# A change to a kernel

A Trainium2 kernel in Tile for eight cores. Each change is traced through the code before it is run; then its result is given, and at the end why.

## The inputs

From the reference program:

~~~python
kernel_name = 'mk_cond_resid_d4_seqx_r4_a94a6c'
~~~

The reference program's inputs, by name, type and shape, before any split over the cores:

~~~text
x: bfloat16 [4, 512, 256]
cond_8: bfloat16 [4, 8]
L0_cond_skill_gate: bfloat16 [8, 256, 1024]
L0_cond_skill_up: bfloat16 [8, 256, 1024]
L0_cond_skill_down: bfloat16 [8, 1024, 256]
L0_cond_shared_gate: bfloat16 [256, 1024]
L0_cond_shared_up: bfloat16 [256, 1024]
L0_cond_shared_down: bfloat16 [1024, 256]
L1_cond_W_up: bfloat16 [8, 512, 256]
L1_cond_b_up: bfloat16 [8, 512]
L1_cond_W_gate: bfloat16 [8, 512, 256]
L1_cond_b_gate: bfloat16 [8, 512]
L1_cond_W_down: bfloat16 [8, 256, 512]
L1_cond_b_down: bfloat16 [8, 256]
L2_cond_weight: bfloat16 [8, 256, 256]
L2_cond_mask: bfloat16 [256, 256]
L2_cond_bias: bfloat16 [256]
L3_cond_W_base: bfloat16 [256, 256]
L3_cond_b_base: bfloat16 [256]
L3_cond_As: bfloat16 [8, 16, 256]
L3_cond_Bs: bfloat16 [8, 256, 16]
~~~

## The kernel

This version passes the check below.

~~~python
import concourse.bass as bass
import concourse.tile as tile
from concourse import mybir
from concourse.libnrt import PhysicalAddress, get_dma_mask_from_physical, logical_to_physical_core_id
from concourse.masks import make_identity
BF16 = mybir.dt.bfloat16
F32 = mybir.dt.float32
U32 = mybir.dt.uint32
ACT = mybir.ActivationFunctionType
ALU = mybir.AluOpType
ENG = mybir.EngineType
P = 128
def input_shard_spec():
    return {
        "x": (("core_a", "core_b"), "hbm", None),
        "cond_8": (("core_a", "core_b"), None),
    }
def kernel(tc, ins, outs):
    nc = tc.nc
    out = outs[0]
    x = ins["x"]
    cond = ins["cond_8"]
    out_rows = out[:, :, :].rearrange("b (h t p) d -> t p (b h) d", h=2, t=2, p=P)
    with (
        tc.tile_pool(name="const", bufs=1) as cp,
        tc.tile_pool(name="wts", bufs=1) as wp,
        tc.tile_pool(name="work", bufs=4) as kp,
        tc.tile_pool(name="psgu", bufs=4, space=bass.MemoryType.PSUM) as pgu,
        tc.tile_pool(name="psacc", bufs=1, space=bass.MemoryType.PSUM) as pacc,
        tc.tile_pool(name="psmisc", bufs=3, space=bass.MemoryType.PSUM) as pm,
    ):
        every = [cp.tile([P, 8, 256], BF16, name=f"every{t}") for t in range(2)]
        mine = [cp.tile([P, 256], BF16, name=f"mine{t}") for t in range(2)]
        ident = cp.tile([P, P], BF16, name="ident")
        warm = cp.tile([P, P], BF16, name="warm")
        nc.vector.memset(warm[:], 0.0)
        make_identity(nc, ident[:])
        pick = cp.tile([P, 8], F32, name="pick")
        nc.gpsimd.memset(pick[:], 1.0)
        nc.gpsimd.affine_select(out=pick[:], in_=pick[:], compare_op=ALU.is_ge, fill=0.0, base=0, pattern=[[-16, 8]], channel_multiplier=1)
        nc.gpsimd.affine_select(out=pick[:], in_=pick[:], compare_op=ALU.is_ge, fill=0.0, base=15, pattern=[[16, 8]], channel_multiplier=-1)
        with tc.manual_schedule(engines={ENG.PE, ENG.DVE, ENG.Activation, ENG.SP}):
            xs = cp.tile([P, 2, 256], BF16, name="xs")
            nc.sync.dma_start(out=xs[:], in_=x[0, :, :].rearrange("(t p) d -> p t d", p=P))
            cbc = cp.tile([P, 8], BF16, name="cbc")
            def view(src, e):
                if e is None:
                    return src[:, :].rearrange("(k p) i -> p k i", p=P)
                return src[bass.ds(e, 1), :, :].rearrange("e (k p) i -> p (e k) i", p=P)
            def load(dst, a):
                nc.sync.dma_start(out=dst, in_=a)
            W = []
            for m in range(3):
                W.append((wp.tile([P, 2, 1024], BF16, name=f"wg{m}"), wp.tile([P, 2, 1024], BF16, name=f"wu{m}"), wp.tile([P, 8, 256], BF16, name=f"wd{m}")))
            def load_mlp(m, e, srcs, lo, hi):
                g, u, d = W[m]
                sg, su, sd = srcs
                load(g[:, :, lo * P:hi * P], view(sg, e)[:, :, lo * P:hi * P])
                load(u[:, :, lo * P:hi * P], view(su, e)[:, :, lo * P:hi * P])
                load(d[:, lo:hi], view(sd, e)[:, lo:hi])
            def load_gu(m, e, srcs, lo, hi):
                for j in range(2):
                    load(W[m][j][:, :, lo * P:hi * P], view(srcs[j], e)[:, :, lo * P:hi * P])
            shared = (ins["L0_cond_shared_gate"], ins["L0_cond_shared_up"], ins["L0_cond_shared_down"])
            skill = (ins["L0_cond_skill_gate"], ins["L0_cond_skill_up"], ins["L0_cond_skill_down"])
            load_gu(0, None, shared, 0, 2)
            load(cbc[:], cond[0:1, :].to_broadcast([P, 8]))
            load(W[0][2][:, 0:2], view(shared[2], None)[:, 0:2])
            for lo, hi in ((2, 5), (5, 8)):
                load_mlp(0, None, shared, lo, hi)
            dum = cp.tile([P, 2], F32, name="dum")
            nc.scalar.activation(out=dum[:], in_=warm[:, 0:2], func=ACT.Gelu_apprx_tanh)
            pw0 = pgu.tile([P, 2, 2, P], F32, name="gu")
            def warm_up(n):
                for _ in range(n):
                    nc.tensor.matmul(pw0[:, 0, 0], lhsT=warm[:], rhs=warm[:], start=True, stop=True)
            warm_up(18)
            xT = cp.tile([P, 2, 256], BF16, name="xT")
            for k in range(2):
                pt = pm.tile([P, 256], BF16, name="pm")
                for t in range(2):
                    nc.tensor.transpose(pt[:, t * P:(t + 1) * P], xs[:, t, k * P:(k + 1) * P], ident[:])
                if k == 0:
                    nc.vector.tensor_copy(out=xT[:, k], in_=pt[:])
                else:
                    nc.scalar.activation(out=xT[:, k], in_=pt[:], func=ACT.Copy)
            warm_up(3)
            cf = cp.tile([P, 8], F32, name="cf")
            nc.vector.tensor_copy(out=cf[:], in_=cbc[:])
            top = cp.tile([P, 8], F32, name="top")
            idx = cp.tile([P, 8], U32, name="idx")
            nc.vector.max(out=top[:], in_=cf[:])
            nc.vector.max_index(out=idx[:], in_max=top[:], in_values=cf[:])
            wx = cp.tile([P, 2], F32, name="wx")
            dl = cp.tile([P, 2], F32, name="dl")
            nc.vector.tensor_tensor(out=dl[:, 0:1], in0=top[:, 0:1], in1=top[:, 1:2], op=ALU.subtract)
            nc.scalar.activation(out=dl[:, 1:2], in_=dl[:, 0:1], func=ACT.Tanh, scale=0.5)
            nc.vector.tensor_scalar(out=wx[:, 0:1], in0=dl[:, 1:2], scalar1=0.5, scalar2=0.5, op0=ALU.mult, op1=ALU.add)
            nc.vector.tensor_scalar(out=wx[:, 1:2], in0=dl[:, 1:2], scalar1=-0.5, scalar2=0.5, op0=ALU.mult, op1=ALU.add)
            e1 = nc.sync.value_load(idx[0:1, 0:1], min_val=0, max_val=7)
            e2 = nc.sync.value_load(idx[0:1, 1:2], min_val=0, max_val=7)
            w2 = wp.tile([P, 8, 2, 256], BF16, name="w2")
            def load_w2(q):
                load(w2[:, 2 * q:2 * q + 2], ins["L2_cond_weight"][2 * q:2 * q + 2, :, :].rearrange("g (k p) t -> p g k t", p=P))
            load_gu(1, e1, skill, 0, 4)
            load(W[1][2][:], view(skill[2], e1))
            load_gu(1, e1, skill, 4, 8)
            load_w2(0)
            load_w2(1)
            brow = wp.tile([12, P], BF16, name="brow")
            load(brow[0:4, :], ins["L1_cond_b_up"][bass.ds(e1, 1), :].rearrange("e (k p) -> (e k) p", p=P))
            load(brow[4:8, :], ins["L1_cond_b_gate"][bass.ds(e1, 1), :].rearrange("e (k p) -> (e k) p", p=P))
            load_gu(2, e2, skill, 0, 4)
            load(brow[8:10, :], ins["L1_cond_b_down"][bass.ds(e1, 1), :].rearrange("e (k p) -> (e k) p", p=P))
            load(brow[10:12, :], ins["L2_cond_bias"][:].rearrange("(k p) -> k p", p=P))
            Bl = wp.tile([P, 8, 2, 16], BF16, name="Bl")
            load(Bl[:].rearrange("p e j r -> p e (j r)"), ins["L3_cond_Bs"][:, :, :].rearrange("e (p j) r -> p e (j r)", j=2))
            Bs = wp.tile([P, 2, 8, 16], BF16, name="Bs")
            nc.gpsimd.tensor_copy(out=Bs[:].rearrange("p j e r -> p e j r"), in_=Bl[:])
            load(W[2][2][:, 0:4], view(skill[2], e2)[:, 0:4])
            wb = wp.tile([P, 2, 256], BF16, name="wb")
            load(wb[:], view(ins["L3_cond_W_base"], None))
            for k in range(2):
                nc.gpsimd.tensor_tensor(out=wb[:, k, k * P:(k + 1) * P], in0=wb[:, k, k * P:(k + 1) * P], in1=ident[:], op=ALU.add)
            As = wp.tile([P, 256], BF16, name="As")
            load(As[:], ins["L3_cond_As"][:, :, :].rearrange("e r c -> (e r) c"))
            load_w2(2)
            load_gu(2, e2, skill, 4, 6)
            load_w2(3)
            load_gu(2, e2, skill, 6, 8)
            for i in (4, 6):
                load(W[2][2][:, i:i + 2], view(skill[2], e2)[:, i:i + 2])
            wup = wp.tile([P, 4, 256], BF16, name="wup")
            load(wup[:], view(ins["L1_cond_W_up"], e1))
            mk = wp.tile([P, 2, 256], BF16, name="mk")
            load(mk[:], view(ins["L2_cond_mask"], None))
            wgt = wp.tile([P, 4, 256], BF16, name="wgt")
            for h in range(2):
                load(wgt[:, 2 * h:2 * h + 2], view(ins["L1_cond_W_gate"], e1)[:, 2 * h:2 * h + 2])
            wdn = wp.tile([P, 2, 512], BF16, name="wdn")
            load(wdn[:], view(ins["L1_cond_W_down"], e1))
            b3 = wp.tile([P, 256], BF16, name="b3")
            load(b3[:], ins["L3_cond_b_base"][:].rearrange("(o d) -> o d", o=1).to_broadcast([P, 256]))
            pid = nc.sync.partition_id()
            for t in range(2):
                nc.gpsimd.memset(every[t][:], 0.0)
            acc = pacc.tile([P, 2, 256], F32, name="acc")
            wsc = [None, wx[:, 0:1], wx[:, 1:2]]
            tiles = [(m, i) for m in range(3) for i in range(8)]
            def gate_up(m, i):
                ps = pgu.tile([P, 2, 256], F32, name="gu")
                for j in range(2):
                    for k in range(2):
                        nc.tensor.matmul(ps[:, j], lhsT=W[m][j][:, k, i * P:(i + 1) * P], rhs=xT[:, k], start=(k == 0), stop=(k == 1))
                ge = kp.tile([P, 256], F32, name="ge")
                nc.scalar.activation(out=ge[:], in_=ps[:, 0], func=ACT.Gelu_apprx_tanh)
                hd = kp.tile([P, 256], BF16, name="hd")
                if m == 0:
                    nc.vector.tensor_tensor(out=hd[:], in0=ge[:], in1=ps[:, 1], op=ALU.mult)
                else:
                    nc.vector.scalar_tensor_tensor(out=hd[:], in0=ge[:], scalar=wsc[m], in1=ps[:, 1], op0=ALU.mult, op1=ALU.mult)
                return m, i, hd
            def down(m, i, hd):
                for k in range(2):
                    nc.tensor.matmul(acc[:, k], lhsT=W[m][2][:, i, k * P:(k + 1) * P], rhs=hd[:],
                                     start=(m, i, k) == (0, 0, 0), stop=(m, i, k) == (2, 7, 1), skip_group_check=True)
            wacc = cp.tile([P, 2, 256], F32, name="wacc")
            wacp = cp.tile([P, 2, 256], F32, name="wacp")
            w2b = cp.tile([P, 2, 256], BF16, name="w2b")
            def w_dve(g):
                if g == 0:
                    nc.vector.tensor_scalar(out=wacc[:], in0=w2[:, g], scalar1=cf[:, g:g + 1], scalar2=None, op0=ALU.mult)
                else:
                    nc.vector.scalar_tensor_tensor(out=wacc[:], in0=w2[:, g], scalar=cf[:, g:g + 1], in1=wacc[:], op0=ALU.mult, op1=ALU.add)
            def w_pool(g):
                if g == 3:
                    nc.scalar.activation(out=wacp[:], in_=w2[:, g], func=ACT.Copy, scale=cf[:, g:g + 1])
                else:
                    wy = kp.tile([P, 2, 256], F32, name="wy", bufs=2)
                    nc.scalar.activation(out=wy[:], in_=w2[:, g], func=ACT.Copy, scale=cf[:, g:g + 1])
                    nc.gpsimd.tensor_tensor(out=wacp[:], in0=wacp[:], in1=wy[:], op=ALU.add)
            def w_merge():
                nc.gpsimd.tensor_tensor(out=wacc[:], in0=wacc[:], in1=wacp[:], op=ALU.add)
            def w_mask():
                nc.gpsimd.tensor_tensor(out=w2b[:], in0=wacc[:], in1=mk[:], op=ALU.mult)
            BsT = cp.tile([P, 256], BF16, name="BsT")
            P3 = cp.tile([P, 2, 256], BF16, name="P3")
            c2 = cp.tile([P, 1], F32, name="c2")
            cpick = cp.tile([P, 8], F32, name="cpick")
            def p3_scale():
                nc.vector.scalar_tensor_tensor(out=cpick[:], in0=cf[:], scalar=2.0, in1=pick[:], op0=ALU.mult, op1=ALU.mult, accum_out=c2[:])
            def p3_lora():
                pbs = pm.tile([P, 256], BF16, name="pm")
                for j in range(2):
                    nc.tensor.transpose(pbs[:, j * P:(j + 1) * P], Bs[:, j].rearrange("p e r -> p (e r)"), ident[:])
                nc.vector.tensor_scalar(out=BsT[:], in0=pbs[:].rearrange("q (j p) -> q p j", j=2), scalar1=c2[:], scalar2=None, op0=ALU.mult)
            def p3_half(c):
                pp = pm.tile([P, 256], F32, name="pm")
                for o in range(2):
                    nc.tensor.matmul(pp[:, o * P:(o + 1) * P], lhsT=wb[:, o, c * P:(c + 1) * P], rhs=ident[:], start=(o == 0), stop=False, skip_group_check=True)
                nc.tensor.matmul(pp[:], lhsT=As[:, c * P:(c + 1) * P], rhs=BsT[:], start=False, stop=True, skip_group_check=True)
                if c == 0:
                    nc.vector.tensor_copy(out=P3[:, c], in_=pp[:])
                else:
                    nc.scalar.activation(out=P3[:, c], in_=pp[:], func=ACT.Copy)
            A = cp.tile([P, 2, 256], BF16, name="A")
            def a_half(t):
                pa = pm.tile([P, 256], F32, name="pm")
                for o in range(2):
                    nc.tensor.matmul(pa[:], lhsT=w2b[:, o, t * P:(t + 1) * P], rhs=P3[:, o], start=(o == 0), stop=(o == 1))
                nc.vector.tensor_tensor(out=A[:, t], in0=pa[:], in1=P3[:, t], op=ALU.add)
            WA = cp.tile([P, 4, 256], BF16, name="WA")
            def wa_quarter(h):
                pw = pm.tile([P, 256], F32, name="pm")
                for k in range(2):
                    nc.tensor.matmul(pw[:], lhsT=wdn[:, k, h * P:(h + 1) * P], rhs=A[:, k], start=(k == 0), stop=(k == 1))
                nc.scalar.activation(out=WA[:, h], in_=pw[:], func=ACT.Copy)
            uT = cp.tile([P, 2, 512], BF16, name="uT")
            gT = cp.tile([P, 2, 512], BF16, name="gT")
            def flip(dst, src, k, pool=pm, name="pm"):
                pt = pool.tile([P, 512], BF16, name=name)
                for h in range(4):
                    nc.tensor.transpose(pt[:, h * P:(h + 1) * P], src[:, h, k * P:(k + 1) * P], ident[:])
                def evac(eng):
                    if eng is nc.vector:
                        eng.tensor_copy(out=dst[:, k], in_=pt[:])
                    else:
                        eng.activation(out=dst[:, k], in_=pt[:], func=ACT.Copy)
                return evac
            bcol = cp.tile([P, 12], F32, name="bcol")
            bb16 = cp.tile([P, 2], BF16, name="bb16")
            bias = cp.tile([P, 256], F32, name="bias")
            def bias_cols():
                pb = pm.tile([P, 256], BF16, name="pm")
                nc.tensor.transpose(pb[:, 0:12], brow[:], ident[0:12, 0:12])
                nc.vector.tensor_copy(out=bcol[:], in_=pb[:, 0:12])
                nc.vector.tensor_copy(out=bb16[:], in_=bcol[:, 10:12])
            def bias_row():
                pbi = pgu.tile([P, 256], F32, name="gu")
                for o in range(2):
                    nc.tensor.matmul(pbi[:], lhsT=bb16[:, o:o + 1].to_broadcast([P, P]), rhs=P3[:, o], start=(o == 0), stop=(o == 1))
                return pbi
            def bias_out(pbi):
                nc.vector.tensor_tensor(out=bias[:], in0=pbi[:], in1=b3[:], op=ALU.add)
            side = {
                (1, 4): [lambda: w_dve(0)], (1, 6): [lambda: w_dve(1)], (1, 7): [lambda: w_pool(3)],
                (2, 0): [lambda: w_dve(2), p3_scale], (2, 1): [p3_lora], (2, 2): [lambda: w_dve(4), lambda: w_pool(5)], (2, 3): [lambda: p3_half(0)],
                (2, 4): [lambda: w_pool(7)], (2, 5): [lambda: w_dve(6), w_merge, lambda: p3_half(1)],
            }
            pend = []
            for tile_ in tiles:
                pend.append(gate_up(*tile_))
                for f in side.get(tile_, []):
                    f()
                if len(pend) > 2:
                    down(*pend.pop(0))
            flip(uT, wup, 0)(nc.vector)
            flip(uT, wup, 1)(nc.scalar)
            nc.scalar.activation(out=dum[:], in_=warm[:, 0:2], func=ACT.Silu)
            down(*pend.pop(0))
            down(*pend.pop(0))
            x1 = cp.tile([P, 2, 2, P], BF16, name="x1")
            x1b = cp.tile([P, 2, 2, P], BF16, name="x1b")
            def x1_of(t):
                nc.vector.tensor_tensor(out=x1[:, t], in0=acc[:, :, t * P:(t + 1) * P], in1=xT[:, :, t * P:(t + 1) * P], op=ALU.add)
            def x1b_of(t):
                for k in range(2):
                    nc.gpsimd.tensor_tensor(out=x1b[:, t, k], in0=x1[:, t, k], in1=bcol[:, 8 + k:9 + k].to_broadcast([P, P]), op=ALU.add)
            x1_of(0)
            bias_cols()
            gt = [flip(gT, wgt, k, pgu, "gu") for k in range(2)]
            gt[0](nc.vector)
            x1_of(1)
            gt[1](nc.vector)
            w_mask()
            x1b_of(0)
            x1b_of(1)
            def proj(ww, t, hs, n):
                ps = pgu.tile([P, n, P], F32, name="gu")
                for a, h in enumerate(hs):
                    for k in range(2):
                        nc.tensor.matmul(ps[:, a], lhsT=ww[:, k, h * P:(h + 1) * P], rhs=x1[:, t, k], start=(k == 0), stop=(k == 1))
                return [(t, h, ps[:, a]) for a, h in enumerate(hs)]
            si = {}
            hid = {}
            def silu(todo):
                for t, h, ps in todo:
                    si[t, h] = kp.tile([P, P], F32, name="si")
                    nc.scalar.activation(out=si[t, h][:], in_=ps, func=ACT.Silu, bias=bcol[:, h:h + 1])
            def gated(todo):
                for t, h, ps in todo:
                    hid[t, h] = kp.tile([P, P], BF16, name="hh", bufs=8)
                    nc.vector.scalar_tensor_tensor(out=hid[t, h][:], in0=ps, scalar=bcol[:, 4 + h:5 + h], in1=si[t, h][:], op0=ALU.add, op1=ALU.mult)
            def final(t, cols):
                po = [pm.tile([P, 256], F32, name="pm") for _ in cols]
                for p, c in zip(po, cols):
                    for k in range(2):
                        nc.tensor.matmul(p[:, c], lhsT=x1b[:, t, k], rhs=A[:, k, c], start=(k == 0), stop=False)
                for p, c in zip(po, cols):
                    for h in range(4):
                        nc.tensor.matmul(p[:, c], lhsT=hid[t, h][:], rhs=WA[:, h, c], start=False, stop=(h == 3))
                    nc.vector.tensor_tensor(out=mine[t][:, c], in0=p[:, c], in1=bias[:, c], op=ALU.add)
            halves = [[slice(0, 256)], [slice(0, P), slice(P, 256)]]
            silu(proj(uT, 0, range(4), 4))
            a_half(0)
            a_half(1)
            todo = proj(gT, 0, range(4), 4)
            bias_out(bias_row())
            gated(todo)
            for h in range(4):
                wa_quarter(h)
            silu(proj(uT, 1, (0, 1), 2))
            gated(proj(gT, 1, (0,), 1))
            final(0, halves[0])
            silu(proj(uT, 1, (2, 3), 2))
            gated(proj(gT, 1, (1,), 1))
            gated(proj(gT, 1, (2, 3), 2))
            final(1, halves[1])
        groups = [(t, lo, hi) for t in range(2) for lo, hi in ((1, 4), (4, 8))]
        with tc.collective(replica_groups=[list(range(8))], shared_outs=[every[0][:], every[1][:]], sems=4) as cc:
            for arm in tc.SwitchCoreId([ENG.Pool], n=256):
                r = arm.logical % 8
                chip = [logical_to_physical_core_id(arm.logical - r + s, arm.node_id_4) for s in range(8)]
                root = PhysicalAddress.from_phys(chip[0], node_id=arm.node_id_4)
                masks = [get_dma_mask_from_physical(c, chip[0]) for c in chip]
                if r == 0:
                    cc.wait_entry_barrier(synchronizes=[every[0][:], every[1][:]])
                for n, (t, lo, hi) in enumerate(groups):
                    if lo <= r < hi:
                        for c in halves[t]:
                            cc.remote_dma(every[t][:, r, c], mine[t][:, c], remote_sem=cc.sems[n], pid=root.pnc, routing_id=root.rid, dma_engine_mask=masks[r])
                    elif r == 0:
                        cc.wait_inc(cc.sems[n], len(halves[t]) * sum(m.bit_count() for m in masks[lo:hi]), acquire=[every[t][:, lo:hi]])
        with tc.manual_schedule(engines={ENG.SP, ENG.Activation}):
            nc.scalar.dma_start(out=out_rows[0][:, 0], in_=mine[0][:])
            for n, (t, lo, hi) in enumerate(groups):
                if n == 2:
                    nc.sync.dma_start(out=out_rows[1][:, 0], in_=mine[1][:])
                nc.sync.dma_start(out=out_rows[t][:, lo:hi], in_=every[t][:, lo:hi], cond=pid == 0)
~~~

## The check

Each version is built for the chip and then run in the instruction-level simulator with its race detector on. The run must end, and the outputs must be finite and agree with the reference within bounds. A version can fail by a data race, a semaphore race, a deadlock, NaN or inf, wrong values, a read of memory that it has not written, or a refusal by the build. The simulator fills memory that was never written with NaN and refuses most reads of bytes that still belong to an earlier tile. Tile gives a tile its slot at its first write; tiles of one tag take their slots in the order in which the code first writes them, while other ready work may be reordered; a deadlock over slots is found when the kernel is built.

## Change 1, to the kernel above

~~~diff
--- before.py
+++ after.py
@@ -14,6 +14,9 @@
     return {
         "x": (("core_a", "core_b"), "hbm", None),
         "cond_8": (("core_a", "core_b"), None),
+        "L3_cond_W_base": ("hbm", None),
+        "L3_cond_Bs": (None, "hbm", None),
+        "L3_cond_b_base": ("hbm",),
     }
 def kernel(tc, ins, outs):
     nc = tc.nc
@@ -31,6 +34,7 @@
     ):
         every = [cp.tile([P, 8, 256], BF16, name=f"every{t}") for t in range(2)]
         mine = [cp.tile([P, 256], BF16, name=f"mine{t}") for t in range(2)]
+        AW = cp.tile([P, 2, 7, P], BF16, name="AW")
         ident = cp.tile([P, P], BF16, name="ident")
         warm = cp.tile([P, P], BF16, name="warm")
         nc.vector.memset(warm[:], 0.0)
@@ -39,6 +43,7 @@
         nc.gpsimd.memset(pick[:], 1.0)
         nc.gpsimd.affine_select(out=pick[:], in_=pick[:], compare_op=ALU.is_ge, fill=0.0, base=0, pattern=[[-16, 8]], channel_multiplier=1)
         nc.gpsimd.affine_select(out=pick[:], in_=pick[:], compare_op=ALU.is_ge, fill=0.0, base=15, pattern=[[16, 8]], channel_multiplier=-1)
+        half = nc.gpsimd.partition_id() % 2
         with tc.manual_schedule(engines={ENG.PE, ENG.DVE, ENG.Activation, ENG.SP}):
             xs = cp.tile([P, 2, 256], BF16, name="xs")
             nc.sync.dma_start(out=xs[:], in_=x[0, :, :].rearrange("(t p) d -> p t d", p=P))
@@ -111,36 +116,38 @@
             load(brow[0:4, :], ins["L1_cond_b_up"][bass.ds(e1, 1), :].rearrange("e (k p) -> (e k) p", p=P))
             load(brow[4:8, :], ins["L1_cond_b_gate"][bass.ds(e1, 1), :].rearrange("e (k p) -> (e k) p", p=P))
             load_gu(2, e2, skill, 0, 4)
+            load(brow[0:4, :], ins["L1_cond_b_up"][bass.ds(e1, 1), :].rearrange("e (k p) -> (e k) p", p=P))
+            load(brow[4:8, :], ins["L1_cond_b_gate"][bass.ds(e1, 1), :].rearrange("e (k p) -> (e k) p", p=P))
+            Bl = wp.tile([64, 8, 2, 16], BF16, name="Bl")
+            load(Bl[:].rearrange("p e j r -> p e (j r)"), ins["L3_cond_Bs"][:, :, :].rearrange("e (p j) r -> p e (j r)", j=2))
+            Bs = wp.tile([64, 2, 8, 16], BF16, name="Bs")
+            nc.gpsimd.tensor_copy(out=Bs[:].rearrange("p j e r -> p e j r"), in_=Bl[:])
             load(brow[8:10, :], ins["L1_cond_b_down"][bass.ds(e1, 1), :].rearrange("e (k p) -> (e k) p", p=P))
-            load(brow[10:12, :], ins["L2_cond_bias"][:].rearrange("(k p) -> k p", p=P))
-            Bl = wp.tile([P, 8, 2, 16], BF16, name="Bl")
-            load(Bl[:].rearrange("p e j r -> p e (j r)"), ins["L3_cond_Bs"][:, :, :].rearrange("e (p j) r -> p e (j r)", j=2))
-            Bs = wp.tile([P, 2, 8, 16], BF16, name="Bs")
-            nc.gpsimd.tensor_copy(out=Bs[:].rearrange("p j e r -> p e j r"), in_=Bl[:])
+            load_w2(2)
             load(W[2][2][:, 0:4], view(skill[2], e2)[:, 0:4])
-            wb = wp.tile([P, 2, 256], BF16, name="wb")
-            load(wb[:], view(ins["L3_cond_W_base"], None))
-            for k in range(2):
-                nc.gpsimd.tensor_tensor(out=wb[:, k, k * P:(k + 1) * P], in0=wb[:, k, k * P:(k + 1) * P], in1=ident[:], op=ALU.add)
+            wb = wp.tile([P, 256], BF16, name="wb")
+            load(wb[:], ins["L3_cond_W_base"][:, :])
+            own = wb[:, bass.ds(half * P, P)]
+            nc.gpsimd.tensor_tensor(out=own, in0=own, in1=ident[:], op=ALU.add)
             As = wp.tile([P, 256], BF16, name="As")
             load(As[:], ins["L3_cond_As"][:, :, :].rearrange("e r c -> (e r) c"))
-            load_w2(2)
+            load_w2(3)
+            load(brow[10:12, :], ins["L2_cond_bias"][:].rearrange("(k p) -> k p", p=P))
+            mk = wp.tile([P, 2, 256], BF16, name="mk")
+            load(mk[:], view(ins["L2_cond_mask"], None))
             load_gu(2, e2, skill, 4, 6)
-            load_w2(3)
             load_gu(2, e2, skill, 6, 8)
             for i in (4, 6):
                 load(W[2][2][:, i:i + 2], view(skill[2], e2)[:, i:i + 2])
+            b3 = wp.tile([P, P], BF16, name="b3")
+            load(b3[:], ins["L3_cond_b_base"][:].rearrange("(o d) -> o d", o=1).to_broadcast([P, P]))
             wup = wp.tile([P, 4, 256], BF16, name="wup")
             load(wup[:], view(ins["L1_cond_W_up"], e1))
-            mk = wp.tile([P, 2, 256], BF16, name="mk")
-            load(mk[:], view(ins["L2_cond_mask"], None))
+            wdn = wp.tile([P, 2, 512], BF16, name="wdn")
+            load(wdn[:], view(ins["L1_cond_W_down"], e1))
             wgt = wp.tile([P, 4, 256], BF16, name="wgt")
             for h in range(2):
                 load(wgt[:, 2 * h:2 * h + 2], view(ins["L1_cond_W_gate"], e1)[:, 2 * h:2 * h + 2])
-            wdn = wp.tile([P, 2, 512], BF16, name="wdn")
-            load(wdn[:], view(ins["L1_cond_W_down"], e1))
-            b3 = wp.tile([P, 256], BF16, name="b3")
-            load(b3[:], ins["L3_cond_b_base"][:].rearrange("(o d) -> o d", o=1).to_broadcast([P, 256]))
             pid = nc.sync.partition_id()
             for t in range(2):
                 nc.gpsimd.memset(every[t][:], 0.0)
@@ -183,38 +190,41 @@
                 nc.gpsimd.tensor_tensor(out=wacc[:], in0=wacc[:], in1=wacp[:], op=ALU.add)
             def w_mask():
                 nc.gpsimd.tensor_tensor(out=w2b[:], in0=wacc[:], in1=mk[:], op=ALU.mult)
-            BsT = cp.tile([P, 256], BF16, name="BsT")
-            P3 = cp.tile([P, 2, 256], BF16, name="P3")
+            BsT = cp.tile([P, P], BF16, name="BsT")
+            P3 = cp.tile([P, 2, P], BF16, name="P3")
             c2 = cp.tile([P, 1], F32, name="c2")
             cpick = cp.tile([P, 8], F32, name="cpick")
             def p3_scale():
                 nc.vector.scalar_tensor_tensor(out=cpick[:], in0=cf[:], scalar=2.0, in1=pick[:], op0=ALU.mult, op1=ALU.mult, accum_out=c2[:])
             def p3_lora():
-                pbs = pm.tile([P, 256], BF16, name="pm")
+                pbs = pm.tile([P, P], BF16, name="pm")
                 for j in range(2):
-                    nc.tensor.transpose(pbs[:, j * P:(j + 1) * P], Bs[:, j].rearrange("p e r -> p (e r)"), ident[:])
-                nc.vector.tensor_scalar(out=BsT[:], in0=pbs[:].rearrange("q (j p) -> q p j", j=2), scalar1=c2[:], scalar2=None, op0=ALU.mult)
-            def p3_half(c):
-                pp = pm.tile([P, 256], F32, name="pm")
+                    nc.tensor.transpose(pbs[:, j * 64:(j + 1) * 64], Bs[:, j].rearrange("p e r -> p (e r)"), ident[0:64, 0:64])
+                nc.vector.tensor_scalar(out=BsT[:].rearrange("q (p j) -> q p j", j=2), in0=pbs[:].rearrange("q (j p) -> q p j", j=2), scalar1=c2[:], scalar2=None, op0=ALU.mult)
+            def p3_own():
+                pp = pm.tile([P, 2, P], F32, name="pm")
+                for c in range(2):
+                    nc.tensor.matmul(pp[:, c], lhsT=wb[:, c * P:(c + 1) * P], rhs=ident[:], start=True, stop=False)
+                    nc.tensor.matmul(pp[:, c], lhsT=As[:, c * P:(c + 1) * P], rhs=BsT[:], start=False, stop=True)
+                nc.scalar.activation(out=P3[:], in_=pp[:], func=ACT.Copy)
+            def bias_row():
+                p = pm.tile([P, P], F32, name="pm")
                 for o in range(2):
-                    nc.tensor.matmul(pp[:, o * P:(o + 1) * P], lhsT=wb[:, o, c * P:(c + 1) * P], rhs=ident[:], start=(o == 0), stop=False, skip_group_check=True)
-                nc.tensor.matmul(pp[:], lhsT=As[:, c * P:(c + 1) * P], rhs=BsT[:], start=False, stop=True, skip_group_check=True)
-                if c == 0:
-                    nc.vector.tensor_copy(out=P3[:, c], in_=pp[:])
-                else:
-                    nc.scalar.activation(out=P3[:, c], in_=pp[:], func=ACT.Copy)
-            A = cp.tile([P, 2, 256], BF16, name="A")
-            def a_half(t):
-                pa = pm.tile([P, 256], F32, name="pm")
-                for o in range(2):
-                    nc.tensor.matmul(pa[:], lhsT=w2b[:, o, t * P:(t + 1) * P], rhs=P3[:, o], start=(o == 0), stop=(o == 1))
-                nc.vector.tensor_tensor(out=A[:, t], in0=pa[:], in1=P3[:, t], op=ALU.add)
-            WA = cp.tile([P, 4, 256], BF16, name="WA")
-            def wa_quarter(h):
-                pw = pm.tile([P, 256], F32, name="pm")
-                for k in range(2):
-                    nc.tensor.matmul(pw[:], lhsT=wdn[:, k, h * P:(h + 1) * P], rhs=A[:, k], start=(k == 0), stop=(k == 1))
-                nc.scalar.activation(out=WA[:, h], in_=pw[:], func=ACT.Copy)
+                    nc.tensor.matmul(p[:], lhsT=bb16[:, o:o + 1].to_broadcast([P, P]), rhs=P3[:, o], start=(o == 0), stop=False)
+                nc.tensor.matmul(p[:], lhsT=ident[:], rhs=b3[:], start=False, stop=True)
+                nc.scalar.activation(out=AW[:, 0, 6], in_=p[:], func=ACT.Copy)
+            def a_own():
+                pa = pm.tile([P, 2, P], F32, name="pm")
+                for t in range(2):
+                    for o in range(2):
+                        nc.tensor.matmul(pa[:, t], lhsT=w2b[:, o, t * P:(t + 1) * P], rhs=P3[:, o], start=(o == 0), stop=(o == 1))
+                nc.vector.tensor_tensor(out=AW[:, 0, 0:2], in0=pa[:], in1=P3[:], op=ALU.add)
+            def wa_own():
+                pw = pm.tile([P, 4, P], F32, name="pm")
+                for h in range(4):
+                    for k in range(2):
+                        nc.tensor.matmul(pw[:, h], lhsT=wdn[:, k, h * P:(h + 1) * P], rhs=AW[:, 0, k], start=(k == 0), stop=(k == 1))
+                return pw
             uT = cp.tile([P, 2, 512], BF16, name="uT")
             gT = cp.tile([P, 2, 512], BF16, name="gT")
             def flip(dst, src, k, pool=pm, name="pm"):
@@ -229,23 +239,15 @@
                 return evac
             bcol = cp.tile([P, 12], F32, name="bcol")
             bb16 = cp.tile([P, 2], BF16, name="bb16")
-            bias = cp.tile([P, 256], F32, name="bias")
             def bias_cols():
                 pb = pm.tile([P, 256], BF16, name="pm")
                 nc.tensor.transpose(pb[:, 0:12], brow[:], ident[0:12, 0:12])
                 nc.vector.tensor_copy(out=bcol[:], in_=pb[:, 0:12])
                 nc.vector.tensor_copy(out=bb16[:], in_=bcol[:, 10:12])
-            def bias_row():
-                pbi = pgu.tile([P, 256], F32, name="gu")
-                for o in range(2):
-                    nc.tensor.matmul(pbi[:], lhsT=bb16[:, o:o + 1].to_broadcast([P, P]), rhs=P3[:, o], start=(o == 0), stop=(o == 1))
-                return pbi
-            def bias_out(pbi):
-                nc.vector.tensor_tensor(out=bias[:], in0=pbi[:], in1=b3[:], op=ALU.add)
             side = {
-                (1, 4): [lambda: w_dve(0)], (1, 6): [lambda: w_dve(1)], (1, 7): [lambda: w_pool(3)],
-                (2, 0): [lambda: w_dve(2), p3_scale], (2, 1): [p3_lora], (2, 2): [lambda: w_dve(4), lambda: w_pool(5)], (2, 3): [lambda: p3_half(0)],
-                (2, 4): [lambda: w_pool(7)], (2, 5): [lambda: w_dve(6), w_merge, lambda: p3_half(1)],
+                (1, 3): [lambda: w_dve(0)], (1, 5): [lambda: w_dve(1), lambda: w_pool(3)], (1, 7): [lambda: w_dve(2)],
+                (2, 0): [p3_scale], (2, 1): [lambda: w_pool(5), lambda: w_dve(4)], (2, 2): [lambda: w_pool(7), p3_lora],
+                (2, 3): [lambda: w_dve(6), w_merge, p3_own, bias_cols], (2, 5): [w_mask, bias_row],
             }
             pend = []
             for tile_ in tiles:
@@ -254,10 +256,11 @@
                     f()
                 if len(pend) > 2:
                     down(*pend.pop(0))
-            flip(uT, wup, 0)(nc.vector)
+            flip(uT, wup, 0)(nc.scalar)
             flip(uT, wup, 1)(nc.scalar)
             nc.scalar.activation(out=dum[:], in_=warm[:, 0:2], func=ACT.Silu)
             down(*pend.pop(0))
+            a_own()
             down(*pend.pop(0))
             x1 = cp.tile([P, 2, 2, P], BF16, name="x1")
             x1b = cp.tile([P, 2, 2, P], BF16, name="x1b")
@@ -267,70 +270,82 @@
                 for k in range(2):
                     nc.gpsimd.tensor_tensor(out=x1b[:, t, k], in0=x1[:, t, k], in1=bcol[:, 8 + k:9 + k].to_broadcast([P, P]), op=ALU.add)
             x1_of(0)
-            bias_cols()
-            gt = [flip(gT, wgt, k, pgu, "gu") for k in range(2)]
-            gt[0](nc.vector)
             x1_of(1)
-            gt[1](nc.vector)
-            w_mask()
+            nc.vector.tensor_copy(out=AW[:, 0, 2:6], in_=wa_own()[:])
             x1b_of(0)
-            x1b_of(1)
-            def proj(ww, t, hs, n):
-                ps = pgu.tile([P, n, P], F32, name="gu")
-                for a, h in enumerate(hs):
-                    for k in range(2):
-                        nc.tensor.matmul(ps[:, a], lhsT=ww[:, k, h * P:(h + 1) * P], rhs=x1[:, t, k], start=(k == 0), stop=(k == 1))
-                return [(t, h, ps[:, a]) for a, h in enumerate(hs)]
-            si = {}
-            hid = {}
-            def silu(todo):
-                for t, h, ps in todo:
-                    si[t, h] = kp.tile([P, P], F32, name="si")
-                    nc.scalar.activation(out=si[t, h][:], in_=ps, func=ACT.Silu, bias=bcol[:, h:h + 1])
-            def gated(todo):
-                for t, h, ps in todo:
-                    hid[t, h] = kp.tile([P, P], BF16, name="hh", bufs=8)
-                    nc.vector.scalar_tensor_tensor(out=hid[t, h][:], in0=ps, scalar=bcol[:, 4 + h:5 + h], in1=si[t, h][:], op0=ALU.add, op1=ALU.mult)
-            def final(t, cols):
-                po = [pm.tile([P, 256], F32, name="pm") for _ in cols]
-                for p, c in zip(po, cols):
-                    for k in range(2):
-                        nc.tensor.matmul(p[:, c], lhsT=x1b[:, t, k], rhs=A[:, k, c], start=(k == 0), stop=False)
-                for p, c in zip(po, cols):
-                    for h in range(4):
-                        nc.tensor.matmul(p[:, c], lhsT=hid[t, h][:], rhs=WA[:, h, c], start=False, stop=(h == 3))
-                    nc.vector.tensor_tensor(out=mine[t][:, c], in0=p[:, c], in1=bias[:, c], op=ALU.add)
-            halves = [[slice(0, 256)], [slice(0, P), slice(P, 256)]]
-            silu(proj(uT, 0, range(4), 4))
-            a_half(0)
-            a_half(1)
-            todo = proj(gT, 0, range(4), 4)
-            bias_out(bias_row())
-            gated(todo)
-            for h in range(4):
-                wa_quarter(h)
-            silu(proj(uT, 1, (0, 1), 2))
-            gated(proj(gT, 1, (0,), 1))
-            final(0, halves[0])
-            silu(proj(uT, 1, (2, 3), 2))
-            gated(proj(gT, 1, (1,), 1))
-            gated(proj(gT, 1, (2, 3), 2))
-            final(1, halves[1])
-        groups = [(t, lo, hi) for t in range(2) for lo, hi in ((1, 4), (4, 8))]
-        with tc.collective(replica_groups=[list(range(8))], shared_outs=[every[0][:], every[1][:]], sems=4) as cc:
+        with tc.collective(replica_groups=[list(range(8))], shared_outs=[every[0][:], every[1][:], AW[:, 1]], sems=5) as cc:
+            def chip_of(arm):
+                r = arm.logical % 8
+                return r, [logical_to_physical_core_id(arm.logical - r + s, arm.node_id_4) for s in range(8)]
             for arm in tc.SwitchCoreId([ENG.Pool], n=256):
-                r = arm.logical % 8
-                chip = [logical_to_physical_core_id(arm.logical - r + s, arm.node_id_4) for s in range(8)]
+                r, chip = chip_of(arm)
+                to = PhysicalAddress.from_phys(chip[r ^ 1], node_id=arm.node_id_4)
+                cc.remote_dma(AW[:, 1], AW[:, 0], remote_sem=cc.sems[4], pid=to.pnc, routing_id=to.rid, dma_engine_mask=get_dma_mask_from_physical(chip[r], chip[r ^ 1]))
+                cc.wait_inc(cc.sems[4], get_dma_mask_from_physical(chip[r ^ 1], chip[r]).bit_count(), acquire=[AW[:, 1]])
+            with tc.manual_schedule(engines={ENG.PE, ENG.DVE, ENG.Activation, ENG.SP}):
+                def proj(ww, t, hs, n):
+                    ps = pgu.tile([P, n, P], F32, name="gu")
+                    for a, h in enumerate(hs):
+                        for k in range(2):
+                            nc.tensor.matmul(ps[:, a], lhsT=ww[:, k, h * P:(h + 1) * P], rhs=x1[:, t, k], start=(k == 0), stop=(k == 1))
+                    return [(t, h, ps[:, a]) for a, h in enumerate(hs)]
+                si = {}
+                hid = {}
+                def silu(todo):
+                    for t, h, ps in todo:
+                        si[t, h] = kp.tile([P, P], F32, name="si")
+                        nc.scalar.activation(out=si[t, h][:], in_=ps, func=ACT.Silu, bias=bcol[:, h:h + 1])
+                def gated(todo):
+                    for t, h, ps in todo:
+                        hid[t, h] = kp.tile([P, P], BF16, name="hh", bufs=8)
+                        nc.vector.scalar_tensor_tensor(out=hid[t, h][:], in0=ps, scalar=bcol[:, 4 + h:5 + h], in1=si[t, h][:], op0=ALU.add, op1=ALU.mult)
+                def final(t, parts):
+                    po = []
+                    for c in parts:
+                        p = pm.tile([P, len(c), P], F32, name="pm")
+                        nc.tensor.matmul(p[:], lhsT=ident[:], rhs=AW[:, c[0]:c[-1] + 1, 6], start=True, stop=False)
+                        for k in range(2):
+                            nc.tensor.matmul(p[:], lhsT=x1b[:, t, k], rhs=AW[:, c[0]:c[-1] + 1, k], start=False, stop=False)
+                        po.append((p, c))
+                    for hs in ((0, 1), (2,), (3,)):
+                        for p, c in po:
+                            for h in hs:
+                                nc.tensor.matmul(p[:], lhsT=hid[t, h][:], rhs=AW[:, c[0]:c[-1] + 1, 2 + h], start=False, stop=(h == 3))
+                    for n, (p, c) in enumerate(po):
+                        dst = mine[t][:, c[0] * P:(c[-1] + 1) * P]
+                        if n == 0:
+                            nc.scalar.activation(out=dst, in_=p[:].rearrange("p c o -> p (c o)"), func=ACT.Copy)
+                        else:
+                            nc.vector.tensor_copy(out=dst, in_=p[:].rearrange("p c o -> p (c o)"))
+                gt = [flip(gT, wgt, k, pgu, "gu") for k in range(2)]
+                gt[0](nc.scalar)
+                gt[1](nc.vector)
+                x1b_of(1)
+                silu(proj(uT, 0, range(4), 4))
+                silu(proj(uT, 1, (0, 1), 2))
+                silu(proj(uT, 1, (2, 3), 2))
+                gated(proj(gT, 0, range(4), 4))
+                gated(proj(gT, 1, (0, 1), 2))
+                gated(proj(gT, 1, (2, 3), 2))
+                final(0, [(0, 1)])
+                final(1, [(0,), (1,)])
+            def sends(t, r):
+                if r % 2 == 0 and t == 0:
+                    return [(slice(0, 256), slice(0, 256))]
+                return [(slice(c * P, (c + 1) * P), slice(d * P, (d + 1) * P)) for c in range(2) for d in [c ^ (r % 2)]]
+            groups = [(t, lo, hi) for t in range(2) for lo, hi in ((1, 4), (4, 8))]
+            for arm in tc.SwitchCoreId([ENG.Pool], n=256):
+                r, chip = chip_of(arm)
                 root = PhysicalAddress.from_phys(chip[0], node_id=arm.node_id_4)
                 masks = [get_dma_mask_from_physical(c, chip[0]) for c in chip]
                 if r == 0:
                     cc.wait_entry_barrier(synchronizes=[every[0][:], every[1][:]])
                 for n, (t, lo, hi) in enumerate(groups):
                     if lo <= r < hi:
-                        for c in halves[t]:
-                            cc.remote_dma(every[t][:, r, c], mine[t][:, c], remote_sem=cc.sems[n], pid=root.pnc, routing_id=root.rid, dma_engine_mask=masks[r])
+                        for src, dst in sends(t, r):
+                            cc.remote_dma(every[t][:, r, dst], mine[t][:, src], remote_sem=cc.sems[n], pid=root.pnc, routing_id=root.rid, dma_engine_mask=masks[r])
                     elif r == 0:
-                        cc.wait_inc(cc.sems[n], len(halves[t]) * sum(m.bit_count() for m in masks[lo:hi]), acquire=[every[t][:, lo:hi]])
+                        cc.wait_inc(cc.sems[n], sum(len(sends(t, q)) * masks[q].bit_count() for q in range(lo, hi)), acquire=[every[t][:, lo:hi]])
         with tc.manual_schedule(engines={ENG.SP, ENG.Activation}):
             nc.scalar.dma_start(out=out_rows[0][:, 0], in_=mine[0][:])
             for n, (t, lo, hi) in enumerate(groups):
~~~

### Trace

1. The diff, hunk by hunk.
   - Input spec: `L3_cond_W_base`, `L3_cond_Bs` and `L3_cond_b_base` are split over "hbm".
   - New `AW` [128,2,7,128] BF16; new Pool value `half`.
   - Loads: `brow[0:4]` and `brow[4:8]` are loaded twice; `Bl`/`Bs` have 64 partitions; `wb` is [128,256] with a register offset; `b3` is [128,128]; `load_w2`, `mk`, `wdn` are reordered.
   - `P3`, `BsT`, `A`, `WA` and the bias cover one output half and end in `AW[:, 0]`.
   - The `side` table is rescheduled; `w_mask`, `bias_cols`, `bias_row`, `a_own` and `wa_own` run earlier.
   - The collective opens earlier, gains `sems[4]` and a pair exchange, and holds the projection code.
   - `sends` permutes halves and sets the wait counts.

2. Does the half agree with the split? `x` is split over (core_a, core_b) and hbm, and `out_rows` orders slots as `(b h)`, so slot r has h = r % 2. `half` is `partition_id() % 2`. For r = 5 the core holds W rows 128..255 and `own` is columns 128..255. The old matmul gave pp[q, o*128+p] = W[o*128+p, c*128+q]; the new one gives the same for o = half, and the identity sits at global row = column. Both operands of the in-place add are SBUF, on Pool, starting at partition 0. The accepted range of the register expression is the builder's own bookkeeping and is not printed.

3. LoRA half. Local Bs is [8,128,16]; `(p j)` with j=2 gives p=64, matching `Bl`. `pbs[:, j*64:(j+1)*64]` receives the transpose of [64,128], that is [128,64], with `ident[0:64, 0:64]`. `BsT` is written through `q (p j) -> q p j`, so column 2p+j holds pbs column j*64+p. Each transpose writes 64 contiguous columns starting on a 4-byte boundary, so the Trainium skill's pairing rule for 2-byte transposes leaves every element at its address (PSUM).

4. Do two groups in one bank disturb each other? `p3_own` runs c=0 start, c=0 stop, then c=1 start, c=1 stop. The second start clears bits but not data (PSUM), and c=0 is already complete. `a_own` closes each t before the next; `wa_own` closes each h, and its four 512-byte pieces fill exactly 2 KiB. In `final(1)` the interleaved groups are in two separate `pm` tiles, hence two banks. No partial sum is overwritten.

5. Is the doubled `brow` load a hazard? The same bytes come from the same expert, and Tile orders the write after write. The transpose of `brow[:]` in `bias_cols` at (2,3) waits for all twelve rows, including `brow[10:12]`. It costs time only.

6. Producers before readers. w_dve runs 0,1,2,4,6 and w_pool 3,5,7, so `wacc` and `wacp` are initialised first. `w_merge` comes at (2,3) after all seven remaining terms, and `w_mask` at (2,5) after `mk` is loaded. `p3_scale` at (2,0) precedes `p3_lora` at (2,2), then `p3_own` at (2,3). `bias_cols` writes `bb16` before `bias_row` at (2,5). `a_own` reads `w2b` and `P3`, both issued earlier. `x1b_of(0)` reads `bcol`, written at (2,3).

7. Is all of `AW[:, 0]` written before it is sent? `bias_row` writes index 6, `a_own` 0:2 and the copy of `wa_own()` 2:6. That covers 7 of 7. The bias row is broadcast over all partitions, and `ident` as lhsT returns it unchanged for each token. Its BF16 rounding resembles that of the final output.

8. Slots of tag "si": bufs=4, and now eight silu tiles come before the first `gated`. Does ACT wait for ever? The fifth silu needs si[0,0] released by `gated` on DVE, which needs the gT projection of t=0 on PE. The "gu" slots go gt0, gt1, u0, u1a; u1b takes gt0's slot after `gt[0](nc.scalar)`, issued before the silus; gT0 takes gt1's after `gt[1](nc.vector)`, issued before any gated. Thus PE reaches gT0 with only four silus done. gated(0,0) frees one si and the fifth silu proceeds. gT1a takes u0's slot, already read; gT1b takes u1a's after silu(1,1), which needs only gated(0,1). `hh` has 8 slots for 8 tiles. No cycle exists.

9. Slots of tag "pm": three. `p3_lora`, `p3_own`, `bias_cols`, `bias_row`, two flips, `a_own` and `wa_own` each have an evacuation issued directly after them. `final` opens one tile, then two. Evacuations wait on nothing that needs a later "pm" tile. Banks total 4+1+3 = 8; `acc` is 2 KiB and is evacuated by `x1_of` after the last `down`.

10. The pair exchange. Core r sends `AW[:, 0]` to `chip[r ^ 1]`, with mask (chip[r], chip[r^1]); the receiver waits for the bit count of (chip[r^1], chip[r]), which is its partner's mask. Only the partner touches that core's `sems[4]`. Every core issues its send before its wait, so no pair deadlocks. `AW[:, 1]` has no local writer, and its first reads are in `final`, behind `acquire=[AW[:, 1]]`.

11. Could the partner write before this core enters the collective? `AW[:, 1]` is in `shared_outs`, and no earlier local access touches those bytes, as AW is the sole tile of its tag in a bufs=1 pool. No explicit `wait_entry_barrier` stands before this send. Whether `remote_dma` itself waits for the receiver's ready signal, and what a later explicit barrier on r == 0 does, are not printed. This stays the largest uncertainty, without a printed line that shows a fault.

12. Pool order: `x1b_of(1)` lies between the two Switch blocks. It needs `x1` and `bcol` only, so either side of the first wait is sound. `final(0)` needs `x1b[:, 0]` from before the collective.

13. Halves at the root. AW index 0 is the core's own half, so for odd r `mine` is swapped. `sends` gives src c, dst c ^ 1: for r=1, t=0 the pairs are (0:128 to 128:256) and (128:256 to 0:128). For r=2, t=0 there is one whole send; for t=1 two straight ones. The wait sums `len(sends(t, q))` times each mask count over the same q, so t=0, lo=1, hi=4 counts 2, 1, 2 sends. Root r=0 is even and its `mine` goes out unswapped.

14. Moving operands: `AW[:, 0:2, 6]` is [128,2,128], 256 columns into 1 KiB. All matmul operands are BF16 into F32 PSUM, and Pool touches no PSUM tile.

15. Forecast: no printed line yields a failure. The riskiest new access is the partner's write to `AW[:, 1]`, closed for readers by `cc.wait_inc(cc.sems[4], ..., acquire=[AW[:, 1]])` and for earlier accesses by there being none. What remains is the unseen entry protocol and the builder's acceptance of the register slice. A pass is the likelier result.

Verdict before the run: it passes the check (chance of passing: 66 in 100).

### Result

The version passed the check.

## Why change 1 passed

A near version produced NaN or inf:

~~~text
concourse.bass_interp.WorkerFailure: Worker process crashed during simulation: 1 (exit code 1), 2 (exit code 1), 3 (exit code 1), 4 (exit code 1), 5 (exit code 1), 6 (exit code 1), 7 (exit code 1), 8 (exit code 1)
Worker 1 raised bass_rust.NonfiniteError: pm_478 has 512 nan elements, 33.33333333333333%
(The other workers' errors are in this exception's `raised`, and on stderr.)
~~~

From that version to this one:

~~~diff
--- before.py
+++ after.py
@@ -123,4 +123,5 @@
             Bs = wp.tile([64, 2, 8, 16], BF16, name="Bs")
             nc.gpsimd.tensor_copy(out=Bs[:].rearrange("p j e r -> p e j r"), in_=Bl[:])
+            load(brow[8:10, :], ins["L1_cond_b_down"][bass.ds(e1, 1), :].rearrange("e (k p) -> (e k) p", p=P))
             load_w2(2)
             load(W[2][2][:, 0:4], view(skill[2], e2)[:, 0:4])
@@ -132,4 +133,5 @@
             load(As[:], ins["L3_cond_As"][:, :, :].rearrange("e r c -> (e r) c"))
             load_w2(3)
+            load(brow[10:12, :], ins["L2_cond_bias"][:].rearrange("(k p) -> k p", p=P))
             mk = wp.tile([P, 2, 256], BF16, name="mk")
             load(mk[:], view(ins["L2_cond_mask"], None))
@@ -245,6 +247,6 @@
             side = {
                 (1, 3): [lambda: w_dve(0)], (1, 5): [lambda: w_dve(1), lambda: w_pool(3)], (1, 7): [lambda: w_dve(2)],
-                (2, 0): [p3_scale], (2, 1): [lambda: w_pool(5), lambda: w_dve(4), bias_cols], (2, 2): [lambda: w_pool(7), p3_lora],
-                (2, 3): [lambda: w_dve(6), w_merge, p3_own], (2, 5): [w_mask, bias_row],
+                (2, 0): [p3_scale], (2, 1): [lambda: w_pool(5), lambda: w_dve(4)], (2, 2): [lambda: w_pool(7), p3_lora],
+                (2, 3): [lambda: w_dve(6), w_merge, p3_own, bias_cols], (2, 5): [w_mask, bias_row],
             }
             pend = []
~~~

The decisive tile is `brow`, twelve rows of which `bias_cols` reads all: `nc.tensor.transpose(pb[:, 0:12], brow[:], ident[0:12, 0:12])`. Four loads must cover it. The change moves the last two of these loads and prints those for `brow[0:4]` and `brow[4:8]` twice, but duplicates do nothing for rows 8 to 11. The lines that keep the version right are the single `load(brow[8:10, :], ...)` and `load(brow[10:12, :], ...)`; Tile makes the transpose depend on them.

The near version lacks exactly those two loads (hunks 1 and 2). Its message, `pm_478 has 512 nan elements, 33.33333333333333%`, fits in number: the transpose writes 128 x 12 = 1536 elements, and four unwritten rows become four columns, 4 x 128 = 512, one third. The message gives only the tile name, but no other write to a `pm` tile in the printed code has 1536 elements, so `pm_478` is `pb`. The rule comes from the check: memory never written holds NaN. Those columns would feed `bb16` and the `x1b` additions. Moving `bias_cols` from (2,1) to (2,3) writes no row and so cannot cure this; that move alone was not run.

On a chip. No chip run of this version is shown, and a pass in the simulator leaves that open.

The trace in hindsight. The forecast was right. Step 5 decided it: the transpose "waits for all twelve rows, including `brow[10:12]`", and all twelve have a load. It treated the doubled loads only as cost and did not name missing rows as the danger.

Step 6 is false in "after all seven remaining terms": eight terms precede `w_merge`, six after the two initialising ones. Step 10 is right that no pair deadlocks, but its reason, "Every core issues its send before its wait", is false: `cc.wait_inc` here executes nothing and holds no engine; this core's later reads and writes of `AW[:, 1]` wait. Step 12's "first wait" in the Pool order rests on the same mistake, though `x1b_of(1)` is sound where it stands.

The pass settles, for the simulator, step 11's doubt on the pair write and step 2's on the register slice, both left to lines not printed.

To carry over. When a change moves or duplicates the loads that fill one tile piece by piece, list the row ranges and check that their union covers every row the whole-tile read takes; a repeated range can hide a missing one.
